# A change to a kernel

A Trainium2 kernel in raw Bass. Each change is traced through the code before it is run; then its result is given, and at the end why.

## The inputs

The reference program's inputs, by name, type and shape:

~~~text
x: float32 [3125, 128]
src: int32 [103125]
dst: int32 [103125]
edge_attr_32: float32 [103125, 32]
L0_gnn_W_msg: float32 [128, 128]
L0_gnn_b_msg: float32 [128]
L0_gnn_W_att: float32 [256, 1]
L0_gnn_b_att: float32 [1]
L0_gnn_W_ih: float32 [384, 128]
L0_gnn_b_ih: float32 [384]
L0_gnn_W_hh: float32 [384, 128]
L0_gnn_b_hh: float32 [384]
L0_gnn_gamma: float32 [128]
L0_gnn_beta: float32 [128]
L2_gnn_W_self: float32 [128, 128]
L2_gnn_b_self: float32 [128]
L2_gnn_W1: float32 [128, 128]
L2_gnn_gamma1: float32 [128]
L2_gnn_beta1: float32 [128]
L2_gnn_rm1: float32 [128]
L2_gnn_rv1: float32 [128]
L2_gnn_W2: float32 [128, 128]
L2_gnn_gamma2: float32 [128]
L2_gnn_beta2: float32 [128]
L2_gnn_rm2: float32 [128]
L2_gnn_rv2: float32 [128]
L3_gnn_W_l: float32 [128, 128]
L3_gnn_W_r: float32 [128, 128]
L3_gnn_W_e: float32 [32, 128]
L3_gnn_att: float32 [8, 16]
L3_gnn_bias: float32 [128]
L3_gnn_ln1_g: float32 [128]
L3_gnn_ln1_b: float32 [128]
L3_gnn_ln2_g: float32 [128]
L3_gnn_ln2_b: float32 [128]
L3_gnn_W1: float32 [128, 256]
L3_gnn_b1: float32 [256]
L3_gnn_W2: float32 [256, 128]
L3_gnn_b2: float32 [128]
~~~

## The kernel

This version passes the check below. Parts that the changes do not touch are left out, as marked.

~~~python
from contextlib import ExitStack
import concourse.bass as bass
from concourse import mybir
F32 = mybir.dt.float32
F16 = mybir.dt.float16
BF16 = mybir.dt.bfloat16
I32 = mybir.dt.int32
I16 = mybir.dt.int16
ALU = mybir.AluOpType
ACT = mybir.ActivationFunctionType
AX = mybir.AxisListType
ENGINE = mybir.EngineType
P = 128
# ... lines 14 to 16 left out
ROW = D
TOGETHER_ROWS = 8
# ... lines 19 to 31 left out
class Shapes:
    def __init__(self, n_nodes, n_edges):
        self.n = n_nodes
        self.nb = -(-n_nodes // P)
        self.last = n_nodes - (self.nb - 1) * P
        self.edges = n_edges
        self.tiles = -(-n_edges // P)
        self.quads = -(-self.tiles // 4)
        self.pairs = self.tiles // 2
        assert self.tiles % 2 == 0
        self.w = 5
        self.nc = -(-(n_nodes + 1) // 8) * 8
        self.cut = self.nc // 8
        self.pad_dst = self.nc - 1
        assert self.cut <= 512 and self.nc <= 16384 and self.nb * self.w <= SLOT
        self.windows = self.pad_dst // self.w + 1
        self.fills = -(-self.windows // STRIDE)
        self.csteps = self.tiles + self.windows - 1
        assert self.csteps <= 2048
        self.strides = -(-self.csteps // STRIDE)
        self.groups = -(-(self.pairs + self.nb - 1) // 2)
        self.padded = -(-self.groups // 16) * 16
    def rows(self, b):
        return P if b < self.nb - 1 else self.last
class Signal:
    def __init__(self, sem, base):
        self.sem, self.base, self.n = sem, base, 0
    def up(self, step=1):
        self.n += step
        return self.sem, step
    def at(self, value):
        return self.base + value
class Net:
    def __init__(self, nc, ctx, s, io, out):
        self.nc, self.ctx, self.s, self.io, self.out = nc, ctx, s, io, out
        self.psum = ctx.enter_context(nc.psum_tensor("psum", [P, 8, 512], F32))
        self.bank = [self.psum[:, i, :] for i in range(8)]
        self.names = 0
        self.free = {False: [], True: []}
        self.held = []
    def sb(self, scope, name, shape, dt=F32, side="left"):
        self.names += 1
        return scope.enter_context(self.nc.sbuf_tensor(f"{name}_{self.names}", shape, dt, side=side))
    def dram(self, name, shape, dt=F32):
        return self.nc.dram_tensor(name, shape, dt, kind="Internal").ap()
    def flag(self, name, gathers=False):
        if self.free[gathers]:
            sem, base = self.free[gathers].pop()
        else:
            self.names += 1
            sem, base = self.ctx.enter_context(self.nc.semaphore(f"{name}_{self.names}")), 0
        self.held.append((gathers, Signal(sem, base)))
        return self.held[-1][1]
# ... lines 85 to 87 left out
    def stage_over(self):
        for gathers, x in self.held:
            self.free[gathers].append((x.sem, x.base + x.n))
# ... lines 91 to 93 left out
    def values(self, engine, row, lo, hi, top):
        _, values = self.nc.values_load_multi_w_load_instructions(
            row[:, lo:hi], engines=[engine], min_val=0, max_val=top,
            skip_runtime_bounds_check_because="the tables are clamped to this range on the chip")
        return list(values)
class Registers:
    def __init__(self, k, engine, row, n, top, at_once=8):
        self.k, self.engine, self.row, self.n, self.top, self.at_once = k, engine, row, n, top, at_once
        self.ready = {}
        self.fill(0)
    def fill(self, i):
        if i < self.n:
            hi = min(self.n, i + self.at_once)
            self.ready.update(zip(range(i, hi), self.k.values(self.engine, self.row, i, hi, self.top)))
    def at(self, i):
        if i % self.at_once == 0:
            self.fill(i + self.at_once)
        return self.ready.pop(i)
    def take(self, i):
        self.fill(i + self.at_once)
        return [self.ready.pop(j) for j in range(i, min(i + self.at_once, self.n))]
class Path:
    def __init__(self, k, scope, name, last, every, src_table, dst_table, shift, windows, nsteps):
        self.k, self.last, self.every, self.src_table, self.dst_table = k, last, every, src_table, dst_table
        self.shift, self.windows = shift, windows
        self.tiles, self.width = last.shape[0] // every, src_table.shape[1]
        self.nch = -(-nsteps // P)
        nch, tiles = self.nch, self.tiles
        self.ends = k.sb(scope, name + "_ends", [P, tiles])
        self.win = k.sb(scope, name + "_win", [P, tiles, every], I32)
        self.junk = k.sb(scope, name + "_junk", [P, tiles])
        self.tile = k.sb(scope, name + "_tile", [P, nch])
        self.found, self.base = k.sb(scope, name + "_found", [P, nch]), k.sb(scope, name + "_base", [P, nch])
        self.window = k.sb(scope, name + "_window", [P, nch])
        self.index = k.sb(scope, name + "_index", [P, nch], I32)
        self.src = k.sb(scope, name + "_src", [P, nch, self.width], I32)
        self.dst = k.sb(scope, name + "_dst", [P, nch, self.width], I32)
        self.loaded, self.based = k.flag(name + "_loaded"), k.flag(name + "_based")
        self.indexed = k.flag(name + "_indexed")
        self.fetched = k.flag(name + "_fetched", True)
    def sync(self, e):
        e.dma_start(self.win[:, :, :].rearrange("p t v -> p (t v)"), self.last.partition_broadcast(P)).then_inc(*self.loaded.up(16))
    def ends_of_tiles(self, e, v, c):
        win, ends = self.win[:, :, self.every - 1], self.ends
        e.wait_ge(self.loaded.sem, self.loaded.at(16))
# ... lines 139 to 143 left out
    def find(self, e, v, c, t):
        ends, step = self.ends, c.step[:, 0:self.nch]
        for c in range(self.nch):
            e.wait_ge(v.sem, v.at(t))
            lo, hi = self.open_tiles(c)
            e.tensor_scalar(self.junk[:, lo:hi], ends[:, lo:hi], step[:, c:c + 1], None, ALU.is_lt,
                                     ALU.add, accum_out=self.found[:, c:c + 1]).then_inc(*v.up())
            t = v.n
            e.wait_ge(v.sem, v.at(t))
            e.tensor_scalar(self.index[:, c:c + 1], self.found[:, c:c + 1], float(lo), None, ALU.add).then_inc(*self.indexed.up())
    def vector(self, e, v, c):
        tile, window, step = self.tile, self.window, c.step[:, 0:self.nch]
        e.wait_ge(self.based.sem, self.based.at(self.nch))
        e.tensor_tensor(tile[:, :], self.found[:, :], self.base[:, :], ALU.add).then_inc(*v.up())
# ... lines 158 to 170 left out
    def gpsimd(self, e):
        for c in range(self.nch):
            e.wait_ge(self.indexed.sem, self.indexed.at(c + 1))
            for to, table in ((self.src, self.src_table), (self.dst, self.dst_table)):
                e.indirect_dma_start(
                    to[:, c, :], None, table, bass.IndirectOffsetOnAxis(ap=self.index[:, c:c + 1], axis=0)).then_inc(*self.fetched.up(16))
# ... lines 177 to 179 left out
class CountTables:
    KEEP = 16
    def __init__(self, k, scope):
        s = k.s
        n, cols = s.csteps, s.nb * s.w
        self.k = k
        def sb(name, shape, dt=F32):
            return k.sb(scope, name, shape, dt, "right")
        self.key, self.low = sb("c_key", [P, n + 1], F16), sb("c_low", [P, n + 1], F16)
        self.fetches = -(-s.strides // AHEAD)
        self.words = -(-AHEAD * (STRIDE + 1) // 4) * 4
        self.place = sb("c_place", [1, self.fetches, self.words], I32)
        self.out = sb("c_out", [1, self.fetches * AHEAD], I32)
        self.lows, self.keys = sb("low_table", [P, P, 2], F16), sb("key_table", [P, cols, 2], F16)
    def stage(self, scope):
# ... lines 195 to 199 left out
        def sb(name, shape, dt=F32):
            return k.sb(scope, name, shape, dt)
        self.src, self.dst = sb("src_rows", [P, 2, kb, P], I32), sb("dst_rows", [P, 2, kb, P], I32)
# ... lines 203 to 205 left out
        self.part = sb("part", [P, 2, kb, P], I32)
        self.diff = sb("diff", [P, 4, kb, P], F16)
        self.dst_diff = sb("dst_diff", [P, kb, P])
        self.end, self.ends = sb("end", [P, kb], I32), sb("ends", [P, kb])
        self.before = sb("before", [P, kb, n], F16)
# ... lines 211 to 214 left out
        self.window = sb("c_window", [1, whole], I32)
        self.fill, self.early = sb("c_fill", [1, strides], I32), sb("c_early", [1, strides])
        self.clear, self.pair, self.column = (sb(x, [1, strides], I32) for x in ("c_clear", "c_pair", "c_column"))
# ... lines 218 to 233 left out
    def compared_to(self, c):
        return sum(len(self.compared(a)) for a in range(c + 1))
    def summed_to(self, c, q):
        order = [(0, 3), (0, 2), (1, 3), (1, 2), (0, 0), (0, 1), (1, 0), (1, 1)]
        order += [(2, 3), (2, 2), (3, 3), (2, 0), (2, 1), (3, 2), (3, 0), (3, 1)]
        return order.index((c, q)) + 1
    def gpsimd(self, e):
        for rows in (self.src, self.dst):
# ... lines 242 to 250 left out
    def sync(self, e):
# ... lines 252 to 254 left out
        for rows, of, here in ((self.dst, io["dst_rows"], self.dst_here), (self.src, io["src_rows"], self.src_here)):
            for j in range(2):
                e.dma_start(rows[:, j, 0:kb - 1, :],
                                    of[j:j + full, :].rearrange("(b p) e -> p b e", p=P)).then_inc(*here.up(16))
                e.dma_start(rows[0:last - j, j, kb - 1, :], of[j + full:tiles, :]).then_inc(*here.up(16))
# ... lines 260 to 317 left out
        at, few = self.banks_of(c), hi - lo
# ... lines 319 to 339 left out
        for to, more in ((self.clear, 1), (self.pair, PAIRS - 1)):
# ... lines 341 to 356 left out
    def tensor(self, e, c, q, banks_free):
        kb, bank, (lo, hi) = self.kb, self.k.bank, self.cuts[c]
        to, few = bank[self.banks_of(c) + q], hi - lo
        if q == 3:
            e.wait_ge(self.v.sem, self.v.at(self.numbered))
            e.wait_ge(self.all_ones.sem, self.all_ones.at(sum(self.fixed(a, b) == 1 for a in range(len(self.cuts)) for b in range(kb))))
# ... lines 363 to 389 left out
        for to, of in ((self.lows, self.iota), (self.keys, self.far)):
# ... lines 391 to 400 left out
def tables(k, c):
# ... lines 402 to 406 left out
    with ExitStack() as scope:
        def sb(name, shape, dt=F32):
            return k.sb(scope, name, shape, dt)
        src_pairs, dst_pairs = (io[x].rearrange("(g k) e -> g (k e)", k=2) for x in ("src_rows", "dst_rows"))
        groups = Path(k, scope, "e", io["dst_last"], 2, src_pairs, dst_pairs, 7, s.nb, 2 * s.padded)
        en = groups.nch
        steps = en * P
        k.e_src = k.dram("e_src", (P, 4 * s.padded), I32)
# ... lines 415 to 418 left out
        k.e_regs = k.dram("e_regs", (2, steps), I32)
# ... lines 420 to 424 left out
        srct, relt = sb("srct", [P, steps, 2], I32), sb("relt", [P, steps, 2])
        pair, rowf = sb("pair", [P, 2, en]), sb("rowf", [2 * en, P], I32)
# ... lines 427 to 439 left out
        new_ready, stored = k.flag("new_ready"), k.flag("stored")
# ... lines 441 to 463 left out
        with k.nc.Block() as block:
# ... lines 465 to 561 left out
            def _(e):
# ... lines 563 to 577 left out
                e.dma_start(k.e_src, srct[:, 0:2 * s.padded, :].rearrange("p g k -> p (g k)")).then_inc(*stored.up(16))
                e.dma_start(k.e_rel, relt[:, 0:2 * s.padded, :].rearrange("p g k -> p (g k)")).then_inc(*stored.up(16))
                for q, r in chunks:
                    e.dma_start(rel_rows[q * P:q * P + r, :], rel16[0:r, q, :]).then_inc(*stored.up(16))
                for j in range(2):
                    e.wait_ge(new_ready.sem, new_ready.at(j + 1))
                    for q, r in chunks:
                        e.dma_start(new_rows[j][q * P:q * P + r, :], new16[0:r, j, q, :]).then_inc(*stored.up(16))
                e.wait_ge(ends_moved.sem, ends_moved.at(2))
                e.dma_start(k.e_regs.rearrange("a (c s) -> (a c) s", s=P), rowf[:, :]).then_inc(*stored.up(16))
                e.dma_start(k.e_rows.rearrange("a (c s) -> (a c) s", s=P), rows3[:, :]).then_inc(*stored.up(16))
                e.wait_ge(stored.sem, stored.at(stored.n))
        k.stage_over()
class RowNorm:
    def __init__(self, k, scope):
        s = k.s
        self.stats, self.mv = k.sb(scope, "row_stats", [P, s.nb, 6]), k.sb(scope, "row_mv", [P, s.nb, 2])
        self.rstd, self.nbias = k.sb(scope, "row_rstd", [P, s.nb]), k.sb(scope, "row_nbias", [P, s.nb])
        self.eps = k.sb(scope, "row_eps", [P, 1])
class Norm:
    def __init__(self, k, scope, x, scale=1.0, room=None):
        self.k, self.x, self.scale = k, x, scale
        room = room or RowNorm(k, scope)
        self.stats, self.mv, self.rstd, self.nbias = room.stats, room.mv, room.rstd, room.nbias
        self.moments, self.root, self.factors = (k.flag(x) for x in ("ln_moments", "ln_root", "ln_factors"))
        self.stats_done, self.rows_done = k.flag("ln_stats_done"), k.flag("ln_rows")
# ... lines 604 to 635 left out
class KnownNorm(Norm):
    def __init__(self, k, scope, x, mv):
        s = k.s
        self.k, self.x, self.mv, self.scale = k, x, mv, 1.0
        self.rstd, self.nbias = k.sb(scope, "ln_rstd", [P, s.nb]), k.sb(scope, "ln_nbias", [P, s.nb])
        self.root, self.factors, self.rows_done = k.flag("ln_root"), k.flag("ln_factors"), k.flag("ln_rows")
# ... lines 642 to 645 left out
def load_nodes(k, e, to, loaded):
    s, full = k.s, (k.s.nb - 1) * P
    e.dma_start(to[:, 0:s.nb - 1, :], k.io["x"][0:full, :].rearrange("(b l) f -> l b f", l=P)).then_inc(*loaded.up(16))
    e.dma_start(to[0:s.last, s.nb - 1, :], k.io["x"][full:s.n, :]).then_inc(*loaded.up(16))
def count_matrix(k, c, counts, room, nodes, w_nodes, factors):
    s, w = k.s, k.s.w
    keep, ring, cols = c.KEEP, 3, s.nb * s.w
# ... lines 653 to 655 left out
    with ExitStack() as scope:
        def sb(name, shape, dt=F32):
            return k.sb(scope, name, shape, dt)
        lows = room.bitcast(F16)[:, 0:ring * keep * P].rearrange("p (r n v i) -> p r n v i", r=ring, n=keep // 2, i=2)
        keys = sb("keys", [P, ring, keep // 2, cols, 2], F16)
# ... lines 661 to 663 left out
        loaded, padded, w_loaded = k.flag("nodes_loaded"), k.flag("nodes_padded"), k.flag("message_weights_loaded")
# ... lines 665 to 668 left out
        with k.nc.Block() as block:
            @block.sync
            def _(e):
                e.wait_ge(padded.sem, padded.at(1))
                load_nodes(k, e, nodes, loaded)
# ... lines 674 to 676 left out
            def _(e):
                e.memset(none[:, :], 0.0).then_inc(*consts.up())
                e.memset(nodes[:, s.nb - 1, :], 0.0).then_inc(*padded.up())
                for q in range(chunks):
                    lo, few = q * keep, min(keep, s.csteps + s.csteps % 2 - q * keep)
                    if q >= ring:
                        e.wait_ge(counted.sem, counted.at(min(s.strides, (q - ring + 1) * per)))
                    for to, table, of in ((lows, c.lows, c.low), (keys, c.keys, c.key)):
# ... lines 685 to 687 left out
                        e.tensor_tensor(
                            to[:, q % ring, 0:few // 2, :, :], every.to_broadcast([P, few // 2, wide_of, 2]),
                            of_step.to_broadcast([P, few // 2, wide_of, 2]), ALU.is_equal).then_inc(*hots.up())
                    if q == stats_at:
                        e.wait_ge(loaded.sem, loaded.at(32))
# ... lines 693 to 699 left out
            def _(e):
# ... lines 701 to 709 left out
                for j in range(s.strides):
                    if j % AHEAD == 0:
                        at = j // AHEAD * c.words
                        fetched = k.values(ENGINE.PE, words, at, at + c.words, last_slot)
                    place = fetched[j % AHEAD * STRIDE:(j % AHEAD + 1) * STRIDE]
                    ahead = fetched[AHEAD * STRIDE + j % AHEAD].with_bounds(min_val=0, max_val=(PAIRS - 1) * 1024)
                    to_clear = [flat[:, 512 * i:][:, bass.ds(ahead, 1)] for i in range(2)]
                    to = [flat[:, bass.ds(at, cols)] for at in place]
# ... lines 718 to 725 left out
                    for i in range(j * STRIDE, min(s.csteps, (j + 1) * STRIDE)):
                        hot = (slice(None), i // keep % ring, i % keep // 2, slice(None), i % 2)
# ... lines 728 to 731 left out
            def _(e):
# ... lines 733 to 737 left out
                outs = Registers(k, ENGINE.Activation, c.out[0:1, :], s.strides, (PAIRS << 16) - 1, 8)
                for j in range(s.strides):
# ... lines 740 to 743 left out
                    to, of = columns_of(bass.ds(column, wide)), slots_of(k.psum[:, bass.ds(2 * pair, 2), :])
# ... lines 745 to 764 left out
class MessageWeights:
    def __init__(self, k, scope):
        self.io = k.io
        self.msg, self.dst = k.sb(scope, "w_msg", [P, D + 1]), k.sb(scope, "w_dst", [P, 1])
        self.b_msg, self.b_att = k.sb(scope, "b_msg", [P, D]), k.sb(scope, "b_att", [P, 1])
    def load(self, e, loaded):
        io = self.io
        for to, what in ((self.msg[:, 0:D], io["L0_gnn_W_msg"]), (self.msg[:, D:D + 1], io["L0_gnn_W_att"][0:D, :]),
# ... lines 773 to 775 left out
            e.dma_start(to, what).then_inc(*loaded.up(16))
def layer0_sums(k, x_out, nodes, ht, counts, w, gates):
    s = k.s
    nc, cut = s.nc, s.cut
    ring, parts = 3, 4
    wide = nc // parts
    qd = x_out[:, :, :].rearrange("p b f -> p (b f)")[:, 0:nc]
    with ExitStack() as scope:
        def sb(name, shape, dt=F32):
            return k.sb(scope, name, shape, dt)
        ps_src = sb("ps_src", [P, s.nb])
        att = sb("att", [P, ring, wide])
# ... lines 788 to 792 left out
        sigmoid, weighted, summed, summed_out = (k.flag(x) for x in ("sigmoid", "weighted", "summed", "summed_out"))
# ... lines 794 to 799 left out
        with k.nc.Block() as block:
# ... lines 801 to 805 left out
            def _(e):
# ... lines 807 to 816 left out
                for n in range(steps):
                    i, c = divmod(n, parts)
# ... lines 819 to 821 left out
                    e.tensor_tensor(att[:, n % ring, :], att[:, n % ring, :],
                                                counts[:, i, c * wide:(c + 1) * wide], ALU.mult).then_inc(*weighted.up())
# ... lines 824 to 827 left out
            def _(e):
# ... lines 829 to 832 left out
                for n in range(steps):
                    i, c = divmod(n, parts)
# ... lines 835 to 842 left out
                    if n >= ring:
                        e.wait_ge(summed.sem, summed.at(2 * (n - ring) + 2))
                    e.activation(att[:, n % ring, :], qd[:, c * wide:(c + 1) * wide], ACT.Sigmoid,
# ... lines 846 to 851 left out
            def _(e):
# ... lines 853 to 871 left out
                for n in range(steps):
                    i, c = divmod(n, parts)
# ... lines 874 to 876 left out
                    e.wait_ge(weighted.sem, weighted.at(n + 1))
                    for j in range(2):
                        e.matmul(k.bank[2 * c + j][:, 0:cut], nodes[:, i, :],
                                           att[:, n % ring, j * cut:(j + 1) * cut],
                                           start=i == 0, stop=i == s.nb - 1).then_inc(*summed.up())
        k.stage_over()
class GateWeights:
    def __init__(self, k, scope):
        self.k = k
        self.ih, self.hh = k.sb(scope, "w_ih", [P, 3 * D]), k.sb(scope, "w_hh", [P, 3 * D])
        self.cols = k.sb(scope, "cols", [P, 8])
    def load(self, e, loaded):
        io, cols = self.k.io, self.cols
        for to, what in ((self.ih[:, :], io["L0_gnn_W_ih_t"]), (self.hh[:, :], io["L0_gnn_W_hh_t"]),
                         (cols[:, 0:3], io["L0_gnn_b_ih_t"]), (cols[:, 3:6], io["L0_gnn_b_hh_t"]),
                         (cols[:, 6:7], self.k.column("L0_gnn_gamma")), (cols[:, 7:8], self.k.column("L0_gnn_beta"))):
            e.dma_start(to, what).then_inc(*loaded.up(16))
TOGETHER = 4
class BlockGroups:
    def __init__(self, s):
        self.all = [(lo, min(lo + TOGETHER, s.nb)) for lo in range(0, s.nb, TOGETHER)]
        assert self.all[-1] == (s.nb - 1, s.nb)
# ... lines 899 to 905 left out
        def sb(name, shape, dt=F32):
            return k.sb(scope, name, shape, dt)
# ... lines 908 to 1006 left out
class Mix:
    def __init__(self, k, scope):
        self.scale, self.shift, self.rows = (k.sb(scope, x, [P, D]) for x in ("mix_scale", "mix_shift", "mix_rows"))
        self.ones = k.sb(scope, "mix_ones", [P, 1])
# ... lines 1011 to 1015 left out
    groups = BlockGroups(s).all
    with ExitStack() as scope:
        def sb(name, shape, dt=F32):
            return k.sb(scope, name, shape, dt)
# ... lines 1020 to 1124 left out
class Halves:
    def __init__(self, k, scope, x, halves, rows):
        self.k, self.halves, self.rows = k, halves, rows
        self.norm = Norm(k, scope, x, F16_SCALE)
        self.high, self.low = k.flag("high"), k.flag("low")
# ... lines 1130 to 1147 left out
        rows, q = s.rows(b), first + b
# ... lines 1149 to 1155 left out
class MlpWeights:
    def __init__(self, k, scope):
        self.k = k
        self.cols, self.fac = k.sb(scope, "cols2", [P, 9]), k.sb(scope, "fac", [P, 2, 2])
        self.w = k.sb(scope, "w2", [P, 3, D])
    def flags(self):
        self.loaded, self.roots, self.shifts = (self.k.flag(q) for q in ("mlp_loaded", "norm_roots", "norm_shifts"))
    def sync(self, e):
        names = ["gamma1", "beta1", "rm1", "rv1", "gamma2", "beta2", "rm2", "rv2", "b_self"]
        for j, name in enumerate(names):
            e.dma_start(self.cols[:, j:j + 1], self.k.column("L2_gnn_" + name)).then_inc(*self.loaded.up(16))
        for j, name in enumerate(("W1", "W2", "W_self")):
            e.dma_start(self.w[:, j, :], self.k.io[f"L2_gnn_{name}_t"]).then_inc(*self.loaded.up(16))
    def scalar(self, e):
        e.wait_ge(self.loaded.sem, self.loaded.at(16 * 12))
# ... lines 1171 to 1196 left out
    groups = BlockGroups(s).all
    by_row = k.io["edge_t"].rearrange("i r e -> r i e")
    with ExitStack() as scope:
        def sb(name, shape, dt=F32):
            return k.sb(scope, name, shape, dt)
        halves = [first, second]
        mlp.flags()
        rows = sb("hs", [P, 2, TOGETHER, D])
# ... lines 1205 to 1339 left out
class AttentionRows:
    def __init__(self, k, scope):
        s, self.passing = k.s, ExitStack()
        def sb(name, shape):
            return k.sb(self.passing, name, shape, F32, "right")
        self.k = k
        self.h = k.sb(scope, "h", [P, s.nb, D], F32, "right")
        self.raw, self.att = sb("w_raw", [P, 3, D]), sb("att_rows", [P, D])
        self.cols = sb("cols3", [P, 3])
        self.outer, self.inner = sb("outer_norm", [P, 2, s.nb]), sb("inner_norm", [P, 2, s.nb])
        self.mv = sb("inner_mv", [P, s.nb, 2])
    def flags(self):
        self.loaded, self.outer_root, self.outer_factors, self.rows_done = (self.k.flag(q) for q in (
# ... lines 1353 to 1355 left out
    def sync(self, e):
        k, io = self.k, self.k.io
        for j in range(4):
            e.dma_start(self.raw[j * DE:(j + 1) * DE, 2, :], io["L3_gnn_W_e"]).then_inc(*self.loaded.up(16))
        for to, what in ((self.att[:, :], io["att_row"].partition_broadcast(P)),
# ... lines 1361 to 1363 left out
            e.dma_start(to, what).then_inc(*self.loaded.up(16))
# ... lines 1365 to 1400 left out
def layer2(k, x, rdeg, counts, halves, norm, mlp, ahead):
    s = k.s
    groups = BlockGroups(s).all
# ... lines 1404 to 1406 left out
    with ExitStack() as scope:
        def sb(name, shape, dt=F32):
            return k.sb(scope, name, shape, dt)
        wide = TOGETHER * P
        tmp = sb("tmp", [P, 3, 2, D])
        mt, ht, rows = sb("mt", [P, wide]), sb("ht2", [P, wide]), sb("hs", [P, TOGETHER, D])
# ... lines 1413 to 1423 left out
        with k.nc.Block() as block:
# ... lines 1425 to 1530 left out
            def _(e):
# ... lines 1532 to 1558 left out
                        if t == hi:
                            e.wait_ge(turned.sem, turned.at(hi))
                            if g:
                                e.wait_ge(left.sem, left.at(g))
                            e.tensor_copy(mt[:, 0:n], means_bank[:, 0:n]).then_inc(*moved.up())
                    if t < late:
                        ahead.vector(e, v, t, groups, norm)
                e.wait_ge(ahead.loaded.sem, ahead.loaded.at(16 * 10))
# ... lines 1567 to 1572 stand in the diff
        self.k, self.steps = k, steps
        self.first = over - -(-2 * steps // (4 * ROW))
        self.by_pair = rows[0:1, self.first:over, :].rearrange("o g f -> o (g f)")[:, 0:2 * steps].rearrange(
            "o (a n v) -> o a n v", a=2, v=2)
        def sb(name, shape, dt=F32):
            return k.sb(scope, name, shape, dt)
        self.src, self.regs = sb("src", [P, 4 * s.padded], I32), sb("regs", [1, 2, steps], I32)
        self.place, self.iota, self.rel = sb("place", [P, 16]), sb("iota", [P, P]), sb("rel", [P, 4 * s.padded])
        self.plan = batches(s.groups)
# ... lines 1582 to 1590 stand in the diff
        for to, what in ((self.src[:, :], k.e_src), (self.place[:, :], io["c_step"]), (self.rel[:, :], k.e_rel),
                         (self.regs[:, :, :], k.e_regs[:, 0:steps].rearrange("(o a) n -> o a n", o=1)),
                         (self.iota[:, :], io["c_iota"].partition_broadcast(P)),
                         (self.by_pair[:, :, :, :], k.e_rows[0:2, 0:steps].rearrange("(o a) (n v) -> o a n v", o=1, v=2)),
                         *((self.firsts[:, b.i:b.i + 1], k.e_rows[2, 2 * b.first:2 * b.first + 1].partition_broadcast(HEADS))
                           for b in self.plan[self.even:]),
# ... lines 1597 to 1602 stand in the diff
    s = k.s
    part = 5
    first = max(hi for lo, hi in BlockGroups(s).all if hi + 7 < s.nb + 3)
    late = s.nb - first
    assert 0 < late <= 5 and first >= 18
    k.xl = k.dram("x_l", (s.n, ROW))
    h, raw, att, cols, inner = ahead.h, ahead.raw, ahead.att, ahead.cols, ahead.inner
    with ExitStack() as scope:
        def sb(name, shape, dt=F32):
            return k.sb(scope, name, shape, dt)
        head_of = sb("head_of", [P, HEADS])
        ut, rows = sb("ut", [P, s.nb * P]), sb("ln_rows", [P, s.nb, D])
# ... lines 1615 to 1619 left out
        split = k.flag("x_r_split")
        both = raw[:, 0:2, :].rearrange("p j f -> p (j f)")
        with k.nc.Block() as block:
            @block.sync
            def _(e):
                tables.sync(e)
                for lo in range(0, s.nb, part):
# ... lines 1627 to 1629 left out
                    e.dma_start(k.xl[lo * P:full * P, :].rearrange("(b l) f -> l b f", l=P),
                                                 xl[:, lo:full, :]).then_inc(*tables.stored.up(16))
                    if hi == s.nb:
                        e.dma_start(k.xl[full * P:s.n, :], xl[0:s.last, full, :]).then_inc(*tables.stored.up(16))
            @block.gpsimd
            def _(e):
                e.memset(k.att_heads[:, :], 0.0).then_inc(*blank.up())
                e.memset(w_e[:, :], 0.0).then_inc(*blank.up())
                e.memset(tables.edges[:, :, :], 0.0)
                e.wait_ge(kept_r.sem, kept_r.at(5))
                row_parts.split(e, 0, split)
            @block.scalar
            def _(e):
                def keep(b):
                    e.wait_ge(kept.sem, kept.at(b + 1))
                    e.activation(xr[:, b, :], k.bank[4 + b % 4][:, ROW:2 * ROW], ACT.Copy).then_inc(*kept_r.up())
# ... lines 1646 to 1665 left out
            def _(e):
                for b in range(s.nb + 2):
# ... lines 1668 to 1672 left out
                    if b == 2:
                        e.matmul(k.bank[7][:, 0:ROW], k.edge_sum[:, 0:1].to_broadcast([P, P]), raw[:, 2, :],
                                             start=True, stop=True).then_inc(*mean_sum.up())
                    if b >= 2:
# ... lines 1677 to 1682 left out
                        e.matmul(k.bank[4 + c % 4][:, 0:2 * ROW], ut[:, c * P:(c + 1) * P], both,
                                              start=True, stop=True).then_inc(*projected.up())
            @block.vector
            def _(e):
# ... lines 1687 to 1694 left out
                for b in range(s.nb + 2):
                    if b < s.nb:
                        move(b)
                    if b == 2:
                        e.wait_ge(mean_sum.sem, mean_sum.at(1))
                        e.tensor_scalar(mean[:, :], k.bank[7][:, 0:ROW], 1.0 / s.edges, None, ALU.mult).then_inc(*mean_kept.up())
                    if b >= 2:
                        e.wait_ge(projected.sem, projected.at(b - 1))
                        e.tensor_copy(xl[:, b - 2, :], k.bank[4 + (b - 2) % 4][:, 0:ROW]).then_inc(*kept.up())
# ... lines 1704 to 1715 left out
                    if b == 15:
                        e.wait_ge(ahead.inner_root.sem, ahead.inner_root.at(1))
                        ahead.factors_of(e, v, inner, ahead.mv, first, s.nb).then_inc(*ahead.inner_factors.up())
                    if b == 3:
                        e.tensor_copy(k.att[:, :], att[:, :]).then_inc(*v.up())
                    if b == 4:
                        e.tensor_copy(w_e[0:DE, :], raw[0:DE, 2, :]).then_inc(*v.up())
# ... lines 1723 to 1728 stand in the diff
        self.xr, self.parts = xr, k.sb(scope, "x_r_parts", [P, s.nb, 3, D], BF16)
        self.rest = rest.rearrange("p (b f) -> p b f", f=D)
    def split(self, e, c, done):
        at, rest = slice(5 * c, 5 * c + 5), self.rest
        part = [self.parts[:, at, q, :] for q in range(3)]
        if done.n:
            e.wait_ge(done.sem, done.at(done.n))
        e.tensor_copy(part[0], self.xr[:, at, :]).then_inc(*done.up())
        t = done.n
        e.wait_ge(done.sem, done.at(t))
        e.tensor_tensor(rest[:, :, :], self.xr[:, at, :], part[0], ALU.subtract).then_inc(*done.up())
        t = done.n
        e.wait_ge(done.sem, done.at(t))
        e.tensor_copy(part[1], rest[:, :, :]).then_inc(*done.up())
        t = done.n
        e.wait_ge(done.sem, done.at(t))
        e.tensor_tensor(part[2], rest[:, :, :], part[1], ALU.subtract).then_inc(*done.up())
class OwnLoops:
    def __init__(self, s, rows):
        per = 4 * ROW
        size = (s.nb + 1 + 5) * ROW
        places = -(-size // per)
        self.first = RING - places
        flat = rows[:, self.first:, :].rearrange("p g f -> p (g f)")
        self.xl = flat[:, 0:s.nb * ROW].rearrange("p (b f) -> p b f", f=ROW)
        self.mean = flat[:, s.nb * ROW:(s.nb + 1) * ROW]
        self.z = flat[:, (s.nb + 1) * ROW:size]
class Batch:
    def __init__(self, i, first, n):
        self.i, self.first, self.n = i, first, n
        self.over, self.two, self.lines = first + n, i % 2, n * HEADS
def batches(groups):
    short = []
    full, rest = divmod(groups - sum(short), TOGETHER_ROWS)
    sizes = [TOGETHER_ROWS] * full + [rest] * (rest > 0) + short
    found, first = [], 0
    for i, n in enumerate(sizes):
        found.append(Batch(i, first, n))
        first += n
    return found
def schedule(plan, groups, lag, late):
    slots, u = [], 0
    while u < groups:
        t, due = len(slots), []
        while u < groups and len(due) < (2 if t >= late else 1) and t >= lag:
            if next(b for b in plan if b.first <= u < b.over).over + 6 > t:
                break
            due.append(u)
            u += 1
        slots.append(due)
    return slots
def attention(k, x, h, xr, w_e, acc, rows, own, loops, tables, row_parts):
    s, io, groups = k.s, k.io, k.s.groups
    steps = 2 * s.padded
    ring, slots, edge_slots, deep, lag = RING, 6, EDGE_SLOTS, 4, TOGETHER_ROWS + 6
# ... lines 1784 to 1787 left out
    here = tables.here
    full = (s.nb - 1) * P
    plan = batches(groups)
    due = schedule(plan, groups, lag, groups)
    due.append([])
    begun = {b.first: b for b in plan}
    def batch_at(t, piece):
        return next((b for b in plan if b.over + piece == t), None)
    def batch_of(g):
        return next(b for b in plan if b.first <= g < b.over)
    def adds(u):
        return 2 * (u + 1) + sum(b.first <= u for b in plan)
    def new_rows(b):
        return 16 * 2 * sum(a.two == b.two and a.i <= b.i for a in plan)
    with ExitStack() as scope:
        def sb(name, shape, dt=F32):
            return k.sb(scope, name, shape, dt)
        src, regs, place, iota, rel = tables.src, tables.regs, tables.place, tables.iota, tables.rel
        by_pair, firsts, rows2, loaded, edges = tables.by_pair, tables.firsts, tables.rows2, tables.loaded, tables.edges
        rel_row, hot = sb("rel_row", [P, slots, 4 * P], I16), sb("hot", [P, 2, 4 * P], BF16)
# ... lines 1808 to 1819 left out
        got = [k.flag("rows_got", True) for _ in range(slots)]
        edge_here, rel_here = [k.flag("edges_here") for _ in range(edge_slots)], [k.flag("rel_here") for _ in range(slots // 2)]
        new_here = [k.flag("new_here") for _ in range(2)]
        hots, products, joined, sloped, leaky, alphas = (k.flag(q) for q in (
            "hots", "logit_products", "joined", "sloped", "leaky", "alphas"))
        trials, lines_here, lines_kept, chained = (k.flag(q) for q in (
            "trials", "lines_here", "lines_kept", "chained"))
        carries_here, carried, tops, less, exps = (k.flag(q) for q in (
            "carries_here", "carried", "tops", "alpha_less", "alpha_exp"))
        back = k.flag("turned_back")
# ... lines 1830 to 1841 stand in the diff
            return 2 * 16 * (g // edge_slots + 1)
        def bank_of(b):
            return k.bank[2 + b.two]
        def alphas_of(b):
            return bank_of(b)[0:b.lines, :]
        def by_head(j, b):
            return k.e_new[j][b.first:b.over, :].rearrange("c (o e) -> c o e", o=1).to_broadcast([b.n, HEADS, 4 * P])
        def rows_at(g):
            return rows[:, g % ring, :]
# ... lines 1851 to 1859 left out
        with k.nc.Block() as block:
            @block.sync
            def _(e):
                e.wait_ge(loaded.sem, loaded.at(here))
                pair = Registers(k, ENGINE.SP, regs[0:1, 0, :], 2 * groups, s.pairs)
                pairs_t = io["edge_t"].rearrange("q (v r) e -> (q v) r e", v=2)
                def rows_of_pair(at):
                    return pairs_t[bass.ds(at, 1), :, :].rearrange("o (t d) e -> d (o t) e", t=2)
                def fetch(g):
                    r, r2, old = g % slots, g % slots // 2, g - slots
                    two = pair.at(2 * g), pair.at(2 * g + 1)
                    if g >= edge_slots:
                        e.wait_ge(products.sem, products.at(g - edge_slots + 1))
                    for j, at in enumerate(two):
                        e.dma_start(edges[0:DE, g % edge_slots, j * 2 * P:(j + 1) * 2 * P].rearrange("d (t e) -> d t e", t=2),
                                    rows_of_pair(at)).then_inc(*edge_here[g % edge_slots].up(16))
                    if g % 2 == 0:
                        if old >= 0:
# ... lines 1878 to 1883 stand in the diff
                        if b.i >= 2:
                            e.wait_ge(less.sem, less.at(3 * (b.i - 1)))
# ... lines 1886 to 1891 stand in the diff
                e.dma_start(xr[0:s.last, s.nb - 1, :], k.xl[full:s.n, :]).then_inc(*own_here.up(16))
                e.wait_ge(own_here.sem, own_here.at(32))
            @block.gpsimd
            def _(e):
                e.wait_ge(loaded.sem, loaded.at(here))
                e.wait_ge(tables.stored.sem, tables.stored.at(tables.stored.n))
                for g in range(groups):
                    r = g % slots
                    if g == tables.first:
                        e.wait_ge(ready.sem, ready.at(1))
                    if g == loops.first:
                        e.wait_ge(owns.sem, owns.at(cuts))
                    if g >= slots:
# ... lines 1905 to 1911 stand in the diff
                            bass.IndirectOffsetOnAxis(ap=src[:, at:at + 1], axis=0)).then_inc(*got[r].up(16))
            @block.tensor
            def _(e):
                def begin(g):
                    two, z = g % 2, z_banks[g % 2]
                    blocks = [block_of.at(2 * g + j) for j in range(2)]
                    due_parts = min(2 * g + 1, s.nb - 1) // 5
                    if due_parts > min(max(2 * g - 1, 0), s.nb - 1) // 5:
                        e.wait_ge(split.sem, split.at(4 * due_parts))
                    e.wait_ge(hots.sem, hots.at(g + 1))
                    if g >= 2:
                        e.wait_ge(leaky.sem, leaky.at(g - 1))
                    for j in range(2):
                        half = slice(j * 2 * P, (j + 1) * 2 * P)
                        for q in range(3):
                            e.matmul(z[:, half], row_parts.parts[:, bass.ds(blocks[j], 1), q, :].rearrange("p o f -> p (o f)"),
                                     hot[:, two, half], start=j + q == 0, stop=False)
                    e.wait_ge(edge_here[g % edge_slots].sem, edge_here[g % edge_slots].at(edge_lap(g)))
# ... lines 1930 to 1936 stand in the diff
                    final.then_inc(*joined.up())
                def head_sums(g):
                    b = batch_of(g)
                    c = g - b.first
                    low = LINES - HEADS - c * HEADS
                    e.wait_ge(leaky.sem, leaky.at(g + 1))
                    if c == 0 and b.i >= 2:
                        e.wait_ge(less.sem, less.at(3 * (b.i - 2) + 1))
# ... lines 1945 to 1960 left out
                def turn_weights(b):
                    if b.i >= 2:
                        e.wait_ge(weighted.sem, weighted.at(plan[b.i - 2].over))
                        e.wait_ge(filled.sem, filled.at(plan[b.i - 2].over))
# ... lines 1965 to 1973 left out
                def sum_rows(u):
# ... lines 1975 to 1985 left out
                    e.wait_ge(weighted.sem, weighted.at(u + 1))
# ... lines 1987 to 1990 left out
                e.wait_ge(loaded.sem, loaded.at(here))
                block_of = Registers(k, ENGINE.PE, regs[0:1, 1, :], 2 * groups, s.nb - 1)
# ... lines 1993 to 2007 left out
            def _(e):
# ... lines 2009 to 2019 left out
                def slope(g):
                    e.wait_ge(joined.sem, joined.at(g + 1))
# ... lines 2022 to 2041 left out
                e.wait_ge(loaded.sem, loaded.at(here))
# ... lines 2043 to 2055 left out
            def _(e):
# ... lines 2057 to 2060 left out
                e.wait_ge(loaded.sem, loaded.at(here))
# ... lines 2062 to 2067 left out
                block_of = Registers(k, ENGINE.DVE, regs[0:1, 1, :], 2 * groups, s.nb - 1)
                def one_hots(g):
                    e.wait_ge(rel_here[g % slots // 2].sem, rel_here[g % slots // 2].at(lap(g)))
                    if g >= 2:
                        e.wait_ge(products.sem, products.at(g - 1))
                    e.tensor_scalar(hot[:, g % 2, :], rel_row[:, g % slots, :], place[:, 0:1], None, ALU.is_equal).then_inc(*hots.up())
# ... lines 2074 to 2130 left out
                def weigh(u):
# ... lines 2132 to 2135 left out
                    e.tensor_tensor(
# ... lines 2137 to 2139 left out
                        ALU.mult).then_inc(*weighted.up())
                    e.tensor_copy(both[:, at, :, D:].rearrange("p v (q h) -> p q v h", h=HEADS),
                                  turned_of(u)).then_inc(*filled.up())
                def add(u):
                    bank = sum_banks[u % 2]
                    blocks = [acc[:, bass.ds(block_of.at(2 * u + j), 1), :].rearrange("p o f -> p (o f)") for j in range(2)]
# ... lines 2146 to 2155 left out
                def add_bias(i):
                    c, second = divmod(i, 2)
                    to = (x if second else h)[:, 5 * c:5 * c + 5, :]
                    e.tensor_tensor(to, to, rows_of(rows2[:, second, :], 5), ALU.add).then_inc(*v.up())
                def own_logits(c):
                    at = slice(5 * c, 5 * c + 5)
                    z_own = loops.z.rearrange("p (b f) -> p b f", f=ROW)
                    if c:
                        e.wait_ge(owns.sem, owns.at(c))
                    else:
                        e.wait_ge(split.sem, split.at(4 * (cuts - 1)))
                    e.tensor_tensor(z_own, loops.xl[:, at, :], xr[:, at, :], ALU.add).then_inc(*v.up())
# ... lines 2168 to 2188 left out
                for t in range(len(due)):
# ... lines 2190 to 2203 left out
                    if t + 1 < cuts:
                        row_parts.split(e, t + 1, split)
# ... lines 2206 to 2211 left out
def feed_forward(k, x, h, acc, xr, own):
# ... lines 2213 to 2218 left out
    with ExitStack() as scope:
        def sb(name, shape, dt=F32):
            return k.sb(scope, name, shape, dt)
# ... lines 2222 to 2226 left out
        rows, spare = sb("ln_rows", [P, s.nb, D]), sb("spare", [P, 1])
        v, loaded = k.flag("forward_vector"), k.flag("forward_loaded")
# ... lines 2229 to 2232 left out
        widened, gelus, narrowed, done = (k.flag(q) for q in ("widened", "gelus", "narrowed", "forward_done"))
# ... lines 2234 to 2246 left out
        with k.nc.Block() as block:
            @block.sync
            def _(e):
                for to, what in ((w1[:, :], io["L3_gnn_W1"]),
# ... lines 2251 to 2253 left out
                    e.dma_start(to, what).then_inc(*loaded.up(16))
                for p in range(parts):
                    lo, hi = p * per, min((p + 1) * per, s.nb - 1)
                    e.wait_ge(done.sem, done.at(2 * (p + 1)))
# ... lines 2258 to 2261 left out
            def _(e):
# ... lines 2263 to 2313 left out
                def end(p):
                    e.wait_ge(based.sem, based.at(p + 1))
                    for i in range(2):
# ... lines 2317 to 2319 left out
                        e.tensor_tensor(to, to, k.bank[6 + i][:, 0:(hi - lo) * D], ALU.add).then_inc(*done.up())
# ... lines 2321 to 2333 left out
            def _(e):
# ... lines 2335 to 2348 left out
                def gelu(p):
                    for i in range(4 * p, 4 * p + 4):
                        c, j = divmod(i, 2)
# ... lines 2352 to 2356 left out
                e.wait_ge(loaded.sem, loaded.at(16 * 5))
# ... lines 2358 to 2372 left out
            def _(e):
# ... lines 2374 to 2382 left out
                def widen(p):
                    e.wait_ge(moved.sem, moved.at(2 * (p + 1)))
                    for i in range(4 * p, 4 * p + 4):
                        c, j = divmod(i, 2)
# ... lines 2387 to 2390 left out
                def narrow(p):
                    e.wait_ge(gelus.sem, gelus.at(4 * (p + 1)))
                    for i in range(2):
                        lo, hi = piece_of(p, i)
                        if p:
                            e.wait_ge(done.sem, done.at(2 * (p - 1) + i + 1))
# ... lines 2397 to 2401 left out
                e.wait_ge(loaded.sem, loaded.at(16 * 5))
# ... lines 2403 to 2418 left out
def layer3(k, x, norm, ahead):
    s = k.s
    with ExitStack() as scope:
        def sb(name, shape, dt=F32):
            return k.sb(scope, name, shape, dt)
        h, xr, own = ahead.h, sb("x_r", [P, s.nb, ROW]), sb("own", [P, s.nb, HEADS])
        acc, w_e = sb("acc", [P, s.nb, D + 2 * HEADS]), sb("w_e", [P, D])
        k.att, k.att_heads = sb("att", [P, D]), sb("att_heads", [P, LINES - HEADS + P])
        rows = sb("rows", [P, RING, 4 * ROW])
        loops = OwnLoops(s, rows)
        tables = EdgeTables(k, scope, rows, loops.first)
        row_parts = RowParts(k, scope, xr, loops.z)
        project(k, x, norm, ahead, xr, loops.xl, loops.mean, w_e, tables, row_parts)
        ahead.passing.close()
        attention(k, x, h, xr, w_e, acc, rows, own, loops, tables, row_parts)
        feed_forward(k, x, h, acc, xr, own)
def gnn_program(nc, n_nodes, n_edges, io, out):
    with ExitStack() as ctx:
# ... lines 2437 to 2440 left out
        tables(k, c)
# ... lines 2442 to 2488 left out
def kernel(**inputs):
# ... lines 2490 to 2494 left out
    io = {name: nc.dram_tensor(name, a.shape, mybir.dt.from_np(a.dtype), kind="ExternalInput").ap()
# ... lines 2496 to 2500 left out
~~~

## The check

Each version is built for the chip and then run in the instruction-level simulator with its race detector on. The run must end, and the outputs must be finite and agree with the reference within bounds. A version can fail by a data race, a semaphore race, a deadlock, NaN or inf, wrong values, a read of memory that it has not written, or a refusal by the build. The simulator fills memory that was never written with NaN and refuses most reads of bytes that still belong to an earlier tile.

## Change 1, to the kernel above

~~~diff
--- before.py
+++ after.py
@@ -1567,6 +1567,16 @@
         k.stage_over()
 def rows_of(row, blocks):
     return row[:, :].rearrange("p (o f) -> p o f", o=1).to_broadcast([P, blocks, row.shape[1]])
+class SyncRows:
+    def __init__(self, i):
+        self.i = i
+        self.done = 2 + -(-(i + 1) * P // ROWS_A_TURN)
+        self.group = self.done + 2
+def sync_rows(groups):
+    found = [SyncRows(0)]
+    while found[-1].group < groups:
+        found.append(SyncRows(len(found)))
+    return found[:-1]
 class EdgeTables:
     def __init__(self, k, scope, rows, over):
         s, steps = k.s, 2 * k.s.padded
@@ -1582,9 +1592,11 @@
         self.even = sum(b.first == TOGETHER_ROWS * b.i for b in self.plan)
         self.firsts = sb("firsts", [HEADS, len(self.plan)])
         self.rows2 = sb("rows2", [P, 2, D])
+        self.by_sync = sync_rows(s.groups)
+        self.sources, self.landing = sb("sources", [1, len(self.by_sync) * P], I32), sb("landing", [P, 2, ROW])
         self.edges = sb("edges", [P, EDGE_SLOTS, 4 * P])
         self.loaded, self.stored = k.lasting("attention_loaded"), k.lasting("x_l_stored")
-        self.here = 16 * (9 + len(self.plan) - self.even)
+        self.here = 16 * (9 + len(self.plan) - self.even + len(self.by_sync))
     def sync(self, e):
         k, steps = self.k, self.steps
         io = k.io
@@ -1597,6 +1609,10 @@
                          (self.rows2[:, 0, :], io["L3_gnn_bias"].partition_broadcast(P)),
                          (self.rows2[:, 1, :], io["L3_gnn_b2"].partition_broadcast(P))):
             e.dma_start(to, what).then_inc(*self.loaded.up(16))
+        for a in self.by_sync:
+            at = 4 * a.group + 3
+            e.dma_start(self.sources[0:1, a.i * P:(a.i + 1) * P], k.e_src[:, at:at + 1].rearrange("p o -> o p"),
+                        allow_slow_non_contiguous=True).then_inc(*self.loaded.up(16))
         e.dma_start(self.firsts[:, 0:self.even], k.e_rows[2, 0:2 * TOGETHER_ROWS * self.even].rearrange("(i v) -> i v", v=2 * TOGETHER_ROWS)[:, 0]
                     .partition_broadcast(HEADS), allow_slow_non_contiguous=True).then_inc(*self.loaded.up(16))
 def project(k, x, norm, ahead, xr, xl, mean, w_e, tables, row_parts):
@@ -1723,6 +1739,7 @@
         k.stage_over()
 RING = 24
 EDGE_SLOTS = 3
+ROWS_A_TURN = 9
 class RowParts:
     def __init__(self, k, scope, xr, rest):
         s = k.s
@@ -1830,12 +1847,17 @@
         spread, factors, filled, weighted = (k.flag(q) for q in ("spread", "factors", "filled", "weighted"))
         far, hot_scalar = k.flag("apart"), k.flag("hot_by_scalar")
         totals, added = k.flag("totals"), k.flag("added")
-        split = k.flag("x_r_split")
+        split, row_here = k.flag("x_r_split"), [k.flag("row_here") for _ in range(2)]
+        placed = k.flag("row_placed")
+        by_sync = tables.by_sync
+        lent = [a.group for a in by_sync]
         z_banks, sum_banks = (k.bank[0], k.bank[1]), (k.bank[6], k.bank[7])
         assert 8 * LINES == 512 and 2 * LINES == P
         def summed_in(t):
             ends = [b.over - 1 for b in plan]
             return [g for g in (t - 2, t - 1) if 0 <= g < groups and (g == t - 1) == (g in ends)]
+        def gathered(g):
+            return 16 * sum(3 if a in lent else 4 for a in range(g % slots, g + 1, slots))
         def lap(g):
             return 16 * (g // slots + 1)
         def edge_lap(g):
@@ -1878,6 +1900,23 @@
                             e.wait_ge(hots.sem, hots.at(old + 2))
                         e.dma_start(rel_row[:, r:r + 2, :], k.e_rel_rows[g:g + 2, :]
                                                         .partition_broadcast(P)).then_inc(*rel_here[r2].up(16))
+                def rows_in_turn(g):
+                    for at in range((g - 2) * ROWS_A_TURN, (g - 1) * ROWS_A_TURN):
+                        i, p = divmod(at, P)
+                        if at < 0 or i >= len(by_sync):
+                            continue
+                        if p == 0 and i >= 2:
+                            e.wait_ge(joined.sem, joined.at(by_sync[i - 2].group + 1))
+                        e.dma_start(tables.landing[p:p + 1, i % 2, :], k.xl[bass.ds(source.at(at), 1), :]).then_inc(*row_here[i % 2].up(16))
+                def place_row(a):
+                    e.wait_ge(row_here[a.i % 2].sem, row_here[a.i % 2].at(16 * P * (a.i // 2 + 1)))
+                    if a.group >= slots:
+                        e.wait_ge(joined.sem, joined.at(a.group - slots + 1))
+                    if a.group >= ring:
+                        e.wait_ge(weighted.sem, weighted.at(a.group - ring + 1))
+                    e.dma_start(rows[:, a.group % ring, 3 * ROW:4 * ROW], tables.landing[:, a.i % 2, :]).then_inc(*placed.up(16))
+                e.wait_ge(tables.stored.sem, tables.stored.at(tables.stored.n))
+                source = Registers(k, ENGINE.SP, tables.sources[0:1, :], len(by_sync) * P, s.n - 1)
                 for g in range(groups):
                     b = batch_at(g, -1)
                     if b:
@@ -1886,6 +1925,10 @@
                         for j in range(2):
                             e.dma_start(new[0:b.lines, b.two, j, :], by_head(j, b)).then_inc(*new_here[b.two].up(16))
                     fetch(g)
+                    a = next((a for a in by_sync if a.group == g + 2), None)
+                    if a:
+                        place_row(a)
+                    rows_in_turn(g)
                 e.wait_ge(products.sem, products.at(groups))
                 e.wait_ge(tables.stored.sem, tables.stored.at(tables.stored.n))
                 e.dma_start(xr[:, 0:s.nb - 1, :], k.xl[0:full, :].rearrange("(b l) f -> l b f", l=P)).then_inc(*own_here.up(16))
@@ -1905,7 +1948,7 @@
                         e.wait_ge(joined.sem, joined.at(g - slots + 1))
                     if g >= ring:
                         e.wait_ge(weighted.sem, weighted.at(g - ring + 1))
-                    for j in range(4):
+                    for j in range(3 if g in lent else 4):
                         at = 4 * g + j
                         e.indirect_dma_start(
                             rows[:, g % ring, j * ROW:(j + 1) * ROW], None, k.xl,
@@ -1930,7 +1973,9 @@
                     e.matmul(z, w_e[:, :], edges[:, g % edge_slots, :], start=False, stop=False).then_inc(*products.up())
                 def join(g):
                     z = z_banks[g % 2]
-                    e.wait_ge(got[g % slots].sem, got[g % slots].at(4 * lap(g)))
+                    e.wait_ge(got[g % slots].sem, got[g % slots].at(gathered(g)))
+                    if g in lent:
+                        e.wait_ge(placed.sem, placed.at(16 * (lent.index(g) + 1)))
                     for j in range(4):
                         final = e.matmul(z[:, j * P:(j + 1) * P], rows_at(g)[:, j * P:(j + 1) * P], k.ident[:, :],
                                          start=False, stop=j == 3, is_transpose=True)
~~~

### Trace

1. The hunks, in order.
 - `SyncRows`/`sync_rows`: Python-time list of lent groups, built from `ROWS_A_TURN`.
 - `EdgeTables.__init__`: new SBUF `sources` [1, len*P] I32 and `landing` [P, 2, ROW] F32; `self.here` grows by 16 per lent group.
 - `EdgeTables.sync`: one more DMA per lent group from `k.e_src` into `sources`, on `loaded`.
 - Constant `ROWS_A_TURN = 9`.
 - Attention head: flags `row_here` (two) and `placed`, list `lent`, function `gathered`.
 - Sync queue: `rows_in_turn`, `place_row`, an early wait on `tables.stored`, a second `Registers` on SP.
 - Sync loop: `place_row`, then `rows_in_turn`, after `fetch(g)`.
 - GpSimd: three gathers rather than four for lent groups.
 - PE `join`: waits on `gathered(g)` and on `placed`.

2. The list. For i=0, `done = 2 + ceil(128/9)` = 17 and `group` = 19. For i=1, 31 and 33; i=2, 45 and 47; i=3, 59 and 61. `while found[-1].group < groups` appends and `found[:-1]` drops the single entry at or past `groups`, so every kept group exists. `ROWS_A_TURN` is defined below the class but above any call.

3. The load of `sources`. `at = 4 * a.group + 3` is the column GpSimd would use as `at = 4 * g + j` with j=3. `k.e_src` is (P, 4*padded) and `group < groups <= padded`, so the column is in bounds. The [P,1] column turned to [1,P] lands at `a.i * P`, so element `i*128 + p` is partition p's source row. The strided read carries `allow_slow_non_contiguous=True`. One increment of 16 per lent group matches `+ len(self.by_sync)` in `here`. SP waits on `loaded.at(here)` before `Registers` reads `sources`. Names and bytes agree.

4. Do all rows issue before the place? `rows_in_turn(g)` covers `(g-2)*9` up to `(g-1)*9`. g=0 gives -18..-10 and g=1 gives -9..-1, skipped by `at < 0`. g=2 gives 0..8. Row 127 falls in g=16 (126..134), and 128..134 already go to the other landing half. `place_row` runs at g = 19-2 = 17, after that. Row 255 falls in g=30 (252..260); the place is at g=31. In general the last row issues at `done - 1`. The index sequence is consecutive, so `source.at` pops in order and refills at every multiple of 8; indices past the end hit `i >= len(by_sync)`.

5. Can `row_here` be met by the wrong increments? The Trainium skill's DMA page warns that two transfers sharing a semaphore can fill an intermediate count. Here the wait for i=0 is 16*128 = 2048, the total of everything issued on `row_here[0]` by then. Rows of i=2 begin at index 256, turn 30, long after turn 17 on the same SP stream. For i=2 the wait is 4096, again the full total. Only full totals are used, so this closes.

6. Reuse of `landing`. i=2 writes the half that i=0's place reads. Before row p=0 comes `joined.at(by_sync[0].group + 1)` = 20. `join(19)` waits `placed.at(16)`, which is completion of the place DMA that read that half. The read is finished before the overwrite. The 128 writes touch 128 distinct partitions.

7. `placed`. It gains 16 per place. The place of group 33 first waits `joined.at(28)`, which includes join 19 and so `placed` 16. Two place DMAs are never in flight together, and 16*(index+1) is unambiguous.

8. `gathered`. g=19 has r=1: a = 1, 7, 13, 19 gives 4+4+4+3 = 15, times 16 = 240. GpSimd issued exactly 15 gathers on `got[1]` by then. g=25 gives 19*16 = 304. For a slot without lent groups the value is `4 * lap(g)`. GpSimd waits `joined` of g-6 before reusing the flag. Consistent.

9. Deadlock by the new SP waits? At turn 31 SP has issued `fetch(31)` and waits for `joined.at(28)`, join of 27. `begin(29)` needs `leaky.at(28)`, so join 27 precedes begin 29, whose edges are already issued. Its gathers do not depend on anything SP has still to issue. `weighted.at(10)` concerns group 9: `schedule` with lag 14 gives u=0..7 at slots 14..21 and u=8 at slot 22, so u=9 is due at slot 23, well behind turn 31. At turn 30 SP waits for `joined.at(20)`, older still. No cycle appears in the printed lines.

10. The destination in `rows`. For group 33, ring index 9 was last used by group 9, and `weighted.at(10)` plus `joined.at(28)` are the same guards GpSimd has. Group 19 is below 24, so only `joined.at(14)` applies. Is ring index 19 free? `nb % 4 == 1`, `first >= 18` and `late <= 5` give nb = 25; `OwnLoops` needs ceil(31/4) = 8 places, so `loops.first` = 16. Index 19, columns 384..511, is flat offset 3*512+384 = 1920, which is `loops.xl` block 15. `own_logits(3)` reads blocks 15..19. GpSimd guards this with `owns.at(cuts)` at g = 16; `place_row` has no such wait.

11. Does another chain order it? SP at turn 17 has passed `products.at(15)` inside `fetch(17)`, so `begin(14)` completed and waited `hots.at(15)`. VectorE therefore issued `one_hots(14)`. `own_logits` runs on VectorE too, and its add carries `v.up()`, so if it sits in an earlier slot and its result is waited on, the read ends before that one-hot. Splits 1 to 4 take slots 0..3 (`if t + 1 < cuts`), and c=0 waits for those 16, so own logits can start about slot 4. GpSimd reaches group 16 after `joined.at(11)`, which fits own logits ending near slots 8 to 10. The calling lines 2206 to 2211 are left out, so the chain is plausible but not printed. The other early tenant, `by_pair`, ends below index 16 and is not touched. This remains the open risk.

12. Source data. The SP rows read `k.xl`, written by DMAs in `project`. The added `tables.stored.at(tables.stored.n)` precedes them, and those same DMAs read `loops.xl`, so that read is also over before the place. Values are bounded by `s.n - 1`, the same indices the gather used.

13. Operands. Row DMA: [1,128] DRAM to one partition of `landing`; place DMA: [P,128] SBUF to SBUF, both F32, both plain DMAs on the SP queue, legal there. Transposes in `join` still read all four column blocks; column 3 is covered by `placed`, and later readers follow `joined`.

14. Resources. `landing` adds 1024 bytes per partition, `sources` 512 per lent group; the total cannot be formed because the attention buffers are left out. SP holds up to 16 more register values beside `pair`'s 16; the Trainium skill does not give the register count. Three more semaphores come from the recycled pool.

15. Weighing. Counts, index order, landing reuse and progress all close. The riskiest access is the place for group 19 into `loops.xl` block 15; what orders it is the chain `hots` to `products.at(15)`, given early own logits. If that chain fails, a data race is the first failure. Space or registers come behind it. The forecast is a pass, with that reservation.

Verdict before the run: it passes the check (chance of passing: 66 in 100).

### Result

The version passed the check.

## Why change 1 passed

A near version failed with a semaphore race:

~~~text
SemaphoreRace: SP (I-25579) waits for semaphore $153 row_here_205 >= 2048, which can be met by SP (I-24385) (incremented it to 16), SP (I-24390) (incremented it to 32), SP (I-24395) (incremented it to 48), SP (I-24400) (incremented it to 64), SP (I-24405) (incremented it to 80), SP (I-24410) (incremented it to 96), SP (I-24415) (incremented it to 112), SP (I-24420) (incremented it to 128), SP (I-24442) (incremented it to 144), SP (I-24458) (incremented it to 160), SP (I-24463) (incremented it to 176), SP (I-24468) (incremented it to 192), SP (I-24473) (incremented it to 208), SP (I-24478) (incremented it to 224), SP (I-24483) (incremented it to 240), SP (I-24488) (incremented it to 256), SP  [cut]
~~~

From that version to this one (the hunks that bear on the fault; 2 others are left out):

~~~diff
--- before.py
+++ after.py
@@ -1848,5 +1848,6 @@
         far, hot_scalar = k.flag("apart"), k.flag("hot_by_scalar")
         totals, added = k.flag("totals"), k.flag("added")
-        split, row_here = k.flag("x_r_split"), k.flag("row_here")
+        split, row_here = k.flag("x_r_split"), [k.flag("row_here") for _ in range(2)]
+        placed = k.flag("row_placed")
         by_sync = tables.by_sync
         lent = [a.group for a in by_sync]
@@ -1905,13 +1908,12 @@
                         if p == 0 and i >= 2:
                             e.wait_ge(joined.sem, joined.at(by_sync[i - 2].group + 1))
-                        e.dma_start(tables.landing[p:p + 1, i % 2, :], k.xl[bass.ds(source.at(at), 1), :]).then_inc(*row_here.up(16))
+                        e.dma_start(tables.landing[p:p + 1, i % 2, :], k.xl[bass.ds(source.at(at), 1), :]).then_inc(*row_here[i % 2].up(16))
                 def place_row(a):
-                    e.wait_ge(row_here.sem, row_here.at(16 * P * (a.i + 1)))
+                    e.wait_ge(row_here[a.i % 2].sem, row_here[a.i % 2].at(16 * P * (a.i // 2 + 1)))
                     if a.group >= slots:
                         e.wait_ge(joined.sem, joined.at(a.group - slots + 1))
                     if a.group >= ring:
                         e.wait_ge(weighted.sem, weighted.at(a.group - ring + 1))
-                    e.dma_start(rows[:, a.group % ring, 3 * ROW:4 * ROW], tables.landing[:, a.i % 2, :]).then_inc(
-                        *got[a.group % slots].up(16))
+                    e.dma_start(rows[:, a.group % ring, 3 * ROW:4 * ROW], tables.landing[:, a.i % 2, :]).then_inc(*placed.up(16))
                 e.wait_ge(tables.stored.sem, tables.stored.at(tables.stored.n))
                 source = Registers(k, ENGINE.SP, tables.sources[0:1, :], len(by_sync) * P, s.n - 1)
~~~

The easiest place to break is the wait before a placement. `rows_in_turn` runs ahead: turn 16 issues rows 126 to 134, so rows 128 to 134 of the second lent group are in flight before `place_row` of group 19 waits in turn 17.

In the near version all rows raised one `row_here`. By that wait 135 rows were issued, 2160 counts, against the 2048 awaited, so seven later rows could stand in for unfinished rows of the first half. The message names this wait, `row_here_205 >= 2048`; its list of increments is cut before the later rows.

Here `.then_inc(*row_here[i % 2].up(16))` gives each half its own semaphore, and the wait is `16 * P * (a.i // 2 + 1)`. Rows of the third group start at index 256, in turn 30, well after turn 17; those of the fourth start at 384, in turn 44, after the second placement in turn 31. Each wait therefore equals everything issued on its semaphore.

The rule is the Trainium skill's on DMA: transfers in flight that share a semaphore can fill a count before an earlier one lands, so one semaphore is needed per in-flight slot. The code and the message agree with it.

On a chip. No chip run of this version is shown, and a pass in the simulator leaves that open.

The trace in hindsight. The forecast was right. Steps 4 and 5 decided it: step 4 saw rows 128 to 134 issued early, and step 5 showed each half's wait to be its full total. One derivation in step 10 is false: "give nb = 25". The three conditions quoted also admit 29, where the largest `hi` below 25 is 24, so `first` is 24 and `late` is 5. The slices `5 * c` to `5 * c + 5` point to 25, and the 3125 rows of `x` in the input list with the printed `self.nb = -(-n_nodes // P)` fix it. Step 14's "come from the recycled pool" is false as well: `flag` gives a semaphore the name it was asked for only when the pool is empty, and the message's `row_here_205`, counted from 0, shows that the pool had run out at that line in the near version, so the added semaphores are most likely new ones. Steps 10 and 11 rest on left-out calls of `own_logits`. The pass settles that the simulator finds no race at that placement and that space and registers suffice in the build; the ordering chain itself stays likely.

To carry over. When DMAs prefetch into two buffer halves, recount at each wait everything already issued on its semaphore: if the next half's transfers are included, give each half its own semaphore.
